# A change to a kernel

A Trainium2 kernel in raw Bass. Each change is traced through the code before it is run; then its result is given, and at the end why.

## The inputs

The reference program's inputs, by name, type and shape:

~~~text
x: float32 [16, 64, 256]
ctx_1024: float32 [16, 1601, 256]
L0_xattn_Wq: float32 [256, 1024]
L0_xattn_Wkv: float32 [256, 2048]
L0_xattn_Wo: float32 [1024, 256]
L0_xattn_ln_g: float32 [256]
L0_xattn_ln_b: float32 [256]
L0_attn_q_heads: float32 [256, 256]
L0_attn_k_heads: float32 [256, 256]
L0_attn_v_heads: float32 [256, 256]
L0_attn_output_proj: float32 [256, 256]
L0_ffn_Wgate: float32 [256, 8]
L0_ffn_bgate: float32 [8]
L0_ffn_W1: float32 [8, 256, 512]
L0_ffn_b1: float32 [8, 512]
L0_ffn_W2: float32 [8, 256, 512]
L0_ffn_b2: float32 [8, 512]
L0_ffn_Wg: float32 [8, 512, 512]
L0_ffn_bg: float32 [8, 512]
L0_ffn_Wl: float32 [8, 512, 512]
L0_ffn_bl: float32 [8, 512]
L0_ffn_W3: float32 [8, 512, 256]
L0_ffn_b3: float32 [8, 256]
~~~

## The kernel

This version passes the check below. Parts that the changes do not touch are left out, as marked.

~~~python
from contextlib import ExitStack
import concourse.bass as bass
from concourse import mybir
F32 = mybir.dt.float32
F32R = mybir.dt.float32r
U32 = mybir.dt.uint32
I32 = mybir.dt.int32
ALU = mybir.AluOpType
ACT = mybir.ActivationFunctionType
AX_X = mybir.AxisListType.X
P = 128
B, NQ, DIM = 16, 64, 256
NK = 1601
HEADS, DH = 16, 64
TOK = B * NQ
TT = TOK // P
DC = DIM // P
PAIRS = HEADS // 2
HALF = TOK // 2
UH = HEADS // 2
UQ = UH * NQ
UNITS = 2 * B
KT = -(-NK // P)
LAST = NK - (KT - 1) * P
# ... lines 25 to 31 stand in the diff
    if isinstance(value, int) and value <= 0:
        return
    eng.wait_ge(sem, value)
def rows(t):
    return LAST if t == KT - 1 else P
class LayerNorm:
    def __init__(self, nc, sb, ps, sem, tag, x, ident, halfpow, split, xn=None):
        self.nc, self.x, self.ident, self.halfpow, self.split = nc, x, ident, halfpow, split
        self.st = sb(f"{tag}_st", [P, TT, 6], F32)
        self.mv = sb(f"{tag}_mv", [P, TT, 2], F32)
        self.ve = sb(f"{tag}_ve", [P, TT], F32)
        self.rstd = sb(f"{tag}_rstd", [P, TT], F32)
        self.xn = sb(f"{tag}_xn", [P, TT, DIM], F32) if xn is None else xn
        if not split:
            self.hT = sb(f"{tag}_hT", [P, DC, TOK], F32)
        if split:
            self.hTh = sb(f"{tag}_hTh", [P, DC, TOK], F32R)
            self.hTl = sb(f"{tag}_hTl", [P, DC, TOK], F32R)
        self.ps = ps
        self.stats = sem(f"{tag}_stats")
        self.aggr = sem(f"{tag}_aggr")
        self.veps = sem(f"{tag}_veps")
        self.root = sem(f"{tag}_root")
        self.norm = sem(f"{tag}_norm")
        self.turned = sem(f"{tag}_turned")
        self.copied = sem(f"{tag}_copied")
        self.high = sem(f"{tag}_high")
        self.low = sem(f"{tag}_low")
# ... lines 60 to 81 left out
        for th in range(2):
# ... lines 83 to 89 left out
        for th in range(2):
# ... lines 91 to 95 left out
        for th in range(2):
# ... lines 97 to 100 left out
    def vector_low(self, v):
        for th in range(2):
            for c in range(DC):
                cols = slice(th * HALF, (th + 1) * HALF)
# ... lines 105 to 111 left out
def constants(nc, ident, ones, halfpow, res_x, x, zeroed, made, x_in):
    with nc.Block() as block:
        @block.gpsimd
        def _(pool):
# ... lines 116 to 119 left out
            pool.affine_select(out=ident[:, :], in_=ident[:, :], compare_op=ALU.not_equal, fill=1.0, base=0,
                               pattern=[[-1, P]], channel_multiplier=1).then_inc(made, 1)
# ... lines 122 to 128 left out
    def sem(name):
        kept.append(ctx.enter_context(nc.semaphore(name)))
        return kept[-1]
# ... lines 132 to 135 left out
class Context:
    def __init__(self, sb):
        self.raw = sb("raw", [P, KT, DIM], F32)
        self.nrm = sb("nrm", [P, KT, DIM], F32)
        self.st = sb("st", [P, KT, 6], F32)
        self.msum, self.mdif, self.vsum = (sb(n, [P, KT], F32) for n in ("msum", "mdif", "vsum"))
        self.ve, self.negmu = sb("ve", [P, KT], F32), sb("negmu", [P, KT], F32)
        self.rstd, self.shift = sb("rstd", [P, KT], F32), sb("shift", [P, KT], F32)
    def load(self, sp, ctx_in, n, t, arrived):
        sp.dma_start(self.raw[0:rows(t), t, :], ctx_in[n, t * P:t * P + rows(t), :]).then_inc(arrived, 16)
# ... lines 146 to 153 left out
    def vector_moments(self, v, c_mom, c_ve, before):
# ... lines 155 to 161 left out
        v.tensor_scalar(vsum[:, :], vsum[:, :], 1.0 / DIM, EPS, ALU.mult, ALU.add).then_inc(c_mom, 1)
        v.wait_ge(c_mom, 5 * before + 5)
        v.scalar_tensor_tensor(out=self.ve[:, :], in0=mdif[:, :], scalar=0.25, in1=vsum[:, :],
                               op0=ALU.mult, op1=ALU.add).then_inc(c_ve, 1)
    def pool_root(self, pool, halfpow, c_rstd, c_shift, before):
        pool.tensor_tensor(self.rstd[:, :], self.ve[:, :], halfpow[:, 0:KT], ALU.pow).then_inc(c_rstd, 1)
        pool.wait_ge(c_rstd, before + 1)
        pool.tensor_tensor(self.shift[:, :], self.negmu[:, :], self.rstd[:, :], ALU.mult).then_inc(c_shift, 1)
class Queries:
    def __init__(self, sb, sem):
        self.raw = sb("qr", [P, DC, UQ], F32)
        self.high = sb("qsh", [P, 2, DC, UQ], F32R)
        self.low = sb("qsl", [P, 2, DC, UQ], F32R)
        self.arrived, self.high_made, self.low_made = sem("q_in"), sem("qs_high"), sem("qs_low")
        self.stored = [sem(f"stored{n}") for n in range(STAGES)]
    def load(self, sp, QT, r, u):
        for c in range(DC):
            src = QT[u * PAIRS // 2:(u + 1) * PAIRS // 2, :, c, bass.ds(r, 1), :]
            sp.dma_start(self.raw[:, c, :].rearrange("p (k n) -> p k n", n=2 * NQ),
                         src.rearrange("k p a n -> p k (a n)")).then_inc(self.arrived, 16)
    def split_high(self, v, u, loads):
        v.wait_ge(self.arrived, 16 * DC * loads)
        v.tensor_copy(self.high[:, u], self.raw[:, :, :]).then_inc(self.high_made, 1)
    def split_low(self, v, u, loads):
# ... lines 186 to 191 stand in the diff
        sb = lambda n, s, d: ctx.enter_context(nc.sbuf_tensor(n, s, d))
        sem = collecting(nc, ctx, spent)
        bank = ctx.enter_context(nc.psum_tensor("q_banks", [P, 8, HALF], F32))
        ln = LayerNorm(nc, sb, bank[:, 0:4, :], sem, "ln1", res_x, ident, halfpow, True)
        wq = sb("wq", [P, DC, HEADS * DH], F32)
        wqh = sb("wqh", [P, DC, HEADS * DH], F32R)
        wql = sb("wql", [P, DC, HEADS * DH], F32R)
        wk = sb("wk", [P, PAIRS, DIM], F32)
        gain_row = sb("gain_row", [P, DIM], F32)
        wk_sum, wk_less = sb("wk_sum", [P, PAIRS], F32), sb("wk_less", [P, PAIRS], F32)
        wkh = sb("wkh", [P, PAIRS, DIM], F32R)
# ... lines 203 to 205 left out
        stage = sb("stage", [P, STAGES, 2, DC, B // 2, 2, NQ], F32)
        wq_in, wk_in = [sem(f"wq_in{j}") for j in range(CUTS)], [sem(f"wk_in{j}") for j in range(2)]
        wq_high, wq_low = sem("wq_high"), sem("wq_low")
        row_in, wk_scaled, wk_summed, wk_meaned = sem("row_in"), sem("wk_scaled"), sem("wk_summed"), sem("wk_meaned")
# ... lines 210 to 225 left out
        with nc.Block() as block:
# ... lines 227 to 341 left out
            def _(v):
# ... lines 343 to 361 left out
                def low_queries(p):
                    for th in range(2):
                        cols = slice(th * HALF, (th + 1) * HALF)
# ... lines 365 to 409 left out
SLOTS = 2 * KT
LAG = KT + 8
# ... lines 412 to 414 left out
class Step:
    def __init__(self, r, c):
        self.r, self.c = r, c
# ... lines 418 to 424 left out
    def unit(self, start):
        c = self.c - start
        if c % KT:
            return None
        r = self.r + c // SLOTS
        if isinstance(r, int) and not 0 <= r < B:
            return None
        return r, c % SLOTS // KT
# ... lines 433 to 454 left out
def clock(eng, step):
    for c in range(-2 * SLOTS, 2 * SLOTS):
        step(Step(0, c))
    with eng.Fori(2, B - 2) as r:
        for c in range(SLOTS):
            step(Step(r, c))
    for c in range(4 * SLOTS):
        step(Step(B - 2, c))
def spread(start):
    return lambda t: start + 5 * t // 3
def value_weights(cx):
    return cx.raw[:, 0:DC * HEADS * DH // DIM, :].rearrange("p a b -> p (a b)").rearrange(
        "p (c h d) -> p c h d", c=DC, h=HEADS)
def output_weights(cx):
# ... lines 469 to 486 stand in the diff
        top_col_s = sb("top_col_s", [P, 4], F32)
        turned, rnow = cx.turned, sb("rnow", [P, KT], F32)
        o = sb("o", [P, 2, DC, UQ], F32)
        score = ps("score", [P, 2, UQ])
        acc = ps("acc", [P, 2, DC, UQ])
        misc = ps("misc", [P, 2, 4, P])
# ... lines 493 to 499 stand in the diff
        q_low, stored = first.low_made, first.stored
        scored, copied, maxed = sem("scored"), sem("copied"), sem("maxed")
        top_turned, top_col, top_spread = sem("top_turned"), sem("top_col"), sem("top_spread")
        shifted, expd, p_high, p_low = sem("shifted"), sem("expd"), sem("p_high"), sem("p_low")
        counting = sem("counting")
        multiplied, drained = sem("multiplied"), sem("drained")
        slot = lambda r, u, t: SLOTS * r + KT * u + t
        unit = lambda r, u: 2 * r + u
        tile = lambda n, t: KT * n + t
        at_norm, at_high, at_low = spread(-12), spread(-11), spread(-10)
        at_turned = lambda g: at_high(TG * g) - 6
        at_raw = lambda t: spread(-11)(t) - SLOTS
        at_stats = lambda t: t - 27
        at_root = -14
        at_rows, at_rows_low = spread(LAG - KT + 1), spread(LAG - KT + 2)
        def begins(r):
# ... lines 516 to 521 stand in the diff
            @block.sync
            def _(sp):
                def step(k):
                    for n, t in later(k.context(at_raw)):
                        wait(sp, c_norm, tile(n - 2, t) + 1)
                        cx.load(sp, ctx_in, n, t, raw_in[t])
                    for n, g in later(k.groups(at_turned)):
                        wait(sp, t_low, tile(n - 1, min(TG * (g + 1), KT)))
                        cx.load_turned(sp, turned_in, turned_last, n, g, turned_arrived[g])
                    if fetched(f := k.unit(-9)):
                        r, u = f
                        if begins(r) and u == 1:
                            for i, landed in enumerate(stored):
                                sp.wait_ge(landed, 64 * len(range(i, PAIRS, STAGES)))
                        sp.wait_ge(q_low, unit(r, u))
                        first.load(sp, QT, r, u)
                    if (f := k.unit(KT + LAG + 1)):
                        r, u = f
                        sp.wait_ge(drained, unit(r, u) + 1)
                        for c in range(DC):
# ... lines 542 to 558 stand in the diff
                pool.memset(cl[:, :, 0:1].bitcast(F32), 0.0).then_inc(counting, 1)
                clear(pool, earlier)
                def step(k):
                    for n, _ in later([(n, 0) for n in k.batch(at_root)]):
                        pool.wait_ge(c_ve, 2 * n)
# ... lines 564 to 569 stand in the diff
                pe.wait_ge(counting, 2)
                def step(k):
                    if (f := k.back(0)):
                        r, u, t = f
                        if t == 0:
                            pe.wait_ge(q_low, unit(r, u) + 1)
                        if u == 0:
                            pe.wait_ge(t_low, tile(r, t) + 1)
                        wait(pe, copied, slot(r, u, t) - 1)
# ... lines 579 to 582 left out
                        m.then_inc(scored, 1)
                    if (f := k.back(LAG)):
                        r, u, t = f
                        if t == 0:
                            wait(pe, drained, unit(r, u) - 1)
                        if u == 0:
                            pe.wait_ge(r_low, tile(r, t) + 1)
                        pe.wait_ge(p_low, slot(r, u, t) + 1)
# ... lines 591 to 596 left out
                    if (f := k.unit(KT + 1)):
                        r, u = f
                        pe.wait_ge(maxed, (KT - 1) * (unit(r, u) + 1))
                        wait(pe, shifted, KT * (unit(r, u) - 1))
                        for q in range(4):
                            m = pe.transpose(misc[:, u, q, :], top[:, q * P:(q + 1) * P], ident[:, :])
                        m.then_inc(top_turned, 1)
                    if (f := k.unit(KT + 3)):
                        r, u = f
                        pe.wait_ge(top_col, unit(r, u) + 1)
# ... lines 607 to 612 stand in the diff
                def step(k):
                    for n in k.batch(0):
                        if not isinstance(n, int) or n > 0:
                            act.wait_ge(c_shift, n)
                        wait(act, copied, SLOTS * n)
                        act.activation(rnow[:, :], rstd[:, :], ACT.Copy).then_inc(rated, 1)
                    if (f := k.back(LAG - 2)):
                        r, u, t = f
                        n = rows(t)
                        act.wait_ge(expd, slot(r, u, t) + 1)
                        wait(act, multiplied, slot(r, u, t) - (RING - 2))
                        act.activation(ph[0:n, ring(t), :], s[0:n, u, t, :], ACT.Copy).then_inc(p_high, 1)
# ... lines 625 to 629 left out
                    for n, t in later(k.context(at_norm)):
                        act.wait_ge(c_shift, n)
                        wait(act, r_low, tile(n - 1, t) + 1)
                        m = rows(t)
                        act.activation(nrm[0:m, t, :], raw[0:m, t, :], ACT.Identity, bias=shift[0:m, t:t + 1],
                                       scale=rstd[0:m, t:t + 1]).then_inc(c_norm, 1)
                    if (f := k.back(0)):
                        r, u, t = f
                        n = rows(t)
                        act.wait_ge(scored, slot(r, u, t) + 1)
                        if begins(r) and u == 1 and t == 0:
                            for i, landed in enumerate(stored):
                                act.wait_ge(landed, 64 * len(range(i, PAIRS, STAGES)))
                        wait(act, p_low, slot(r - 1, u, t) + 1)
                        if u == 0 and t == 0:
                            act.wait_ge(rated, r + 1)
                        act.activation(s[0:n, u, t, :], score[0:n, slot(0, u, t) % 2, :], ACT.Copy,
                                       scale=rnow[0:n, t:t + 1]).then_inc(copied, 1)
                    for n, t in k.context(at_high):
                        g = t // TG
                        if isinstance(n, int) and n == 0:
                            act.wait_ge(turned0[g], 16)
                        else:
                            act.wait_ge(turned_arrived[g], 16 * n)
                        wait(act, scored, slot(n - 1, 1, t) + 1)
                        m = rows(t)
                        act.activation(th[:, t, :, 0:m], turned[:, t, :, 0:m], ACT.Copy).then_inc(t_high, 1)
                    if (f := k.unit(KT + LAG)):
                        r, u = f
# ... lines 659 to 664 stand in the diff
                def step(k):
                    if (f := k.unit(KT + 2)):
                        r, u = f
                        v.wait_ge(top_turned, unit(r, u) + 1)
                        wait(v, top_spread, unit(r, u))
                        v.tensor_reduce(top_col_s[:, :], misc[:, u], AX_X, ALU.max).then_inc(top_col, 1)
                    if (f := k.back(LAG - 4)):
                        r, u, t = f
                        n = rows(t)
                        if t == 0:
                            v.wait_ge(top_spread, unit(r, u) + 1)
                        v.tensor_tensor(s[0:n, u, t, :], s[0:n, u, t, :], misc[0:n, u], ALU.subtract
                                        ).then_inc(shifted, 1)
                    if (f := k.back(LAG - 1)):
# ... lines 679 to 681 left out
                        v.tensor_tensor(pl[0:n, ring(t), :], s[0:n, u, t, :], ph[0:n, ring(t), :].bitcast(F32),
                                        ALU.subtract).then_inc(p_low, 1)
                    if (f := k.back(1)):
                        r, u, t = f
                        n = rows(t)
                        if t == 1:
                            wait(v, top_turned, unit(r, u))
# ... lines 689 to 709 left out
                    for n, t in k.context(at_low):
                        m = rows(t)
                        v.wait_ge(t_high, tile(n, t) + 1)
                        v.tensor_tensor(tl[:, t, :, 0:m], turned[:, t, :, 0:m], th[:, t, :, 0:m].bitcast(F32),
                                        ALU.subtract).then_inc(t_low, 1)
                    for n, t in k.context(at_rows_low):
                        m = rows(t)
                        v.wait_ge(r_high, tile(n, t) + 1)
                        v.tensor_tensor(cl[0:m, t, 1:DIM], nrm[0:m, t, 1:DIM], ch[0:m, t, 1:DIM].bitcast(F32),
                                        ALU.subtract).then_inc(r_low, 1)
                    for n, t in k.context(at_rows):
                        m = rows(t)
# ... lines 722 to 807 stand in the diff
                        j = 2 * p + t
                        pe.wait_ge(at_in[j % ATS], 16 * (j // ATS + 1))
                        for c in range(DC):
                            for hh in range(2):
                                m = pe.matmul(pv[hh * DH:(hh + 1) * DH, t, :],
                                              wf[:, c, (2 * p + hh) * DH:(2 * p + hh + 1) * DH],
# ... lines 814 to 827 stand in the diff
                    if p + 1 < PAIRS:
                        values(p + 1)
                    if p == 0:
                        pe.wait_ge(wo_low, 1)
                    for i in range(TT):
                        if i % (TT // 2) == 0:
                            pe.wait_ge(v_low, 2 * p + i // (TT // 2) + 1)
                        w = slice(i * P, (i + 1) * P)
                        m = three_passes(pe, po[:, i, :], vh[:, p % 2, w], vl[:, p % 2, w], woh[:, p, :], wol[:, p, :],
                                         p == 0 and i % 2 == 0, p == PAIRS - 1, skip_group_check=True)
                        if p == PAIRS - 1:
                            m.then_inc(out_made, 1)
                        elif i == TT - 1:
# ... lines 841 to 852 stand in the diff
                        wait(act, v_scaled, 2 * p + t)
                        act.activation(iv[:, :], pi[:, t, :], ACT.Copy).then_inc(i_copied, 1)
                        act.wait_ge(v_scaled, 2 * p + t + 1)
                        if p >= 2:
# ... lines 857 to 876 stand in the diff
                        v.wait_ge(i_copied, 2 * p + t + 1)
                        v.wait_ge(v_made, 2 * p + t + 1)
                        wait(v, v_low, 2 * p + t)
                        v.tensor_tensor(vu[:, :], pv[:, t, :], iv[:, :], ALU.mult).then_inc(v_scaled, 1)
# ... lines 881 to 891 stand in the diff
def self_attention(nc, res_x, ident, halfpow, Wqkv, WoT, XG):
    with ExitStack() as ctx:
        sb = lambda n, s, d: ctx.enter_context(nc.sbuf_tensor(n, s, d))
        sem = lambda n: ctx.enter_context(nc.semaphore(n))
        bank = ctx.enter_context(nc.psum_tensor("s_banks", [P, 8, HALF], F32))
        ln = LayerNorm(nc, sb, bank[:, 0:4, :], sem, "ln2", res_x, ident, halfpow, False)
        w = sb("w_qkv", [P, 3, DC, DIM], F32)
        wo = sb("w_so", [P, DC, DIM], F32)
        qT = sb("s_qT", [P, DC, TOK], F32)
        vb = sb("s_vb", [P, B, SPAIRS, 2 * SD], F32)
# ... lines 902 to 912 left out
        w_in, wo_in, nil_set, cleared = sem("s_w_in"), sem("s_wo_in"), sem("s_nil_set"), sem("s_cleared")
        g1, g2, g3, cast, v_zero = sem("s_g1"), sem("s_g2"), sem("s_g3"), sem("s_cast"), sem("s_v_zero")
        q_made, q_copied, k_made, k_laid = sem("s_q_made"), sem("s_q_copied"), sem("s_k_made"), sem("s_k_laid")
        k_laid0, v_made, v_laid = sem("s_k_laid0"), sem("s_v_made"), sem("s_v_laid")
        scored, topped, shifted, expd, summed, inverted, normed = (
            sem("s_scored"), sem("s_topped"), sem("s_shifted"), sem("s_expd"), sem("s_summed"), sem("s_inverted"),
            sem("s_normed"))
        turned, a_copied, o_made, o_copied, y_made, added = (sem("s_turned"), sem("s_a_copied"), sem("s_o_made"),
# ... lines 921 to 923 left out
        with nc.Block() as block:
            @block.sync
            def _(sp):
# ... lines 927 to 930 left out
                flat = XG.rearrange("(p n m) d -> p n (m d)", p=P, n=pieces)
# ... lines 932 to 936 left out
            def _(pool):
# ... lines 938 to 941 left out
                pool.affine_select(out=mine8[:, :], in_=mine8[:, :], compare_op=ALU.is_ge, fill=0.0, base=0,
                                   pattern=[[-SD, 8]], channel_multiplier=1).then_inc(g2, 1)
                pool.affine_select(out=above[:, :], in_=above[:, :], compare_op=ALU.is_ge, fill=-1e30, base=0,
                                   pattern=[[-1, NQ]], channel_multiplier=1).then_inc(g2, 1)
                pool.affine_select(out=above2[:, :], in_=above2[:, :], compare_op=ALU.is_ge, fill=-1e30, base=-NQ,
                                   pattern=[[-1, NQ]], channel_multiplier=1).then_inc(g2, 1)
                pool.wait_ge(g2, 3)
                pool.affine_select(out=mine8[:, :], in_=mine8[:, :], compare_op=ALU.is_ge, fill=0.0, base=SD - 1,
                                   pattern=[[SD, 8]], channel_multiplier=-1).then_inc(g2, 1)
# ... lines 951 to 1127 left out
            def _(v):
# ... lines 1129 to 1148 left out
                def invert(i):
                    v.wait_ge(expd, i + 1)
                    if i >= 2:
                        v.wait_ge(inverted, i - 1)
                        v.wait_ge(normed, i - 1)
                    v.tensor_reduce(tot[:, i % 2], s[:, i % 4], AX_X, ALU.add).then_inc(summed, 1)
                    v.wait_ge(summed, i + 1)
                    v.reciprocal(inv[:, i % 2], tot[:, i % 2]).then_inc(inverted, 1)
# ... lines 1157 to 1172 left out
E, F = 8, 512
FC = F // P
TOP = 2
# ... lines 1176 to 1178 left out
BIASES = 4 * FC
def route(nc, res_x, ident, ones, halfpow, Wgate, bgate, xn, share, comb, place, placef, spots, owner, earlier):
    with ExitStack() as ctx:
        sb = lambda n, s, d: ctx.enter_context(nc.sbuf_tensor(n, s, d))
        ps = lambda n, s: ctx.enter_context(nc.psum_tensor(n, s, F32))
        sem = lambda n: ctx.enter_context(nc.semaphore(n))
# ... lines 1185 to 1189 left out
        before = sb("r_before", [P, P], F32)
# ... lines 1191 to 1205 left out
        ends = sb("r_ends", [P, 4, E], F32)
        base = sb("r_base", [P, E], F32)
# ... lines 1208 to 1222 left out
        at, n = {}, 0
# ... lines 1224 to 1351 left out
def experts(nc, res_x, ident, W1, W2, Wg, Wl, W3, Bias, b3, XG, YG, xn, share, comb, place, placef, spots, owner, out):
    with ExitStack() as ctx:
        sb = lambda n, s, d: ctx.enter_context(nc.sbuf_tensor(n, s, d))
        ps = lambda n, s: ctx.enter_context(nc.psum_tensor(n, s, F32))
        sem = lambda n: ctx.enter_context(nc.semaphore(n))
# ... lines 1357 to 1362 left out
        bias = sb("e_bias", [P, 2, BIASES], F32)
# ... lines 1364 to 1382 left out
        py = ps("py", [P, MT // P, DIM])
# ... lines 1384 to 1386 left out
        x_in, bx_in, bg_in = ([sem(f"e_{n}{b}") for b in range(2)] for n in ("x_in", "bx_in", "bg_in"))
# ... lines 1388 to 1390 left out
        turned, x_high, x_low = sem("e_turned"), sem("e_x_high"), sem("e_x_low")
# ... lines 1392 to 1417 left out
        with nc.Block() as block:
# ... lines 1419 to 1546 left out
            def _(act):
                def first(i):
# ... lines 1549 to 1575 left out
                def step(i, b, h):
# ... lines 1577 to 1580 left out
                    if on(i + 1):
                        for f in range(FC):
# ... lines 1583 to 1586 left out
                            act.activation(x1[:, f % 2, :], pp[:, f, 0, :], ACT.Identity,
                                           bias=bias[:, 1 - b, f:f + 1]).then_inc(x1_done, 1)
# ... lines 1589 to 1601 left out
                    if on(i):
                        for f in range(FC):
# ... lines 1604 to 1607 left out
                            act.activation(tanh[:, f % 2, :], pp[:, f, 0, :], ACT.Tanh, scale=0.5,
                                           bias=halfg[:, b, f:f + 1]).then_inc(tanh_done, 1)
                            act.activation(g[:, f % 2, :], pp[:, f, 0, :], ACT.Identity,
                                           bias=bias[:, b, 2 * FC + f:2 * FC + f + 1]).then_inc(g_done, 1)
# ... lines 1612 to 1621 left out
            def _(v):
                def first(i):
# ... lines 1624 to 1700 left out
    with ExitStack() as ctx:
        sem = lambda n: ctx.enter_context(nc.semaphore(n))
        got = ctx.enter_context(nc.sbuf_tensor("f_got", [P, TT, TOP, DIM], F32))
        half = ctx.enter_context(nc.sbuf_tensor("f_half", [P, TOP, TT], F32))
# ... lines 1705 to 1712 left out
        with nc.Block() as block:
# ... lines 1714 to 1752 left out
            def _(sp):
                sp.dma_start(b3s[:, :], b3).then_inc(b3_in, 16)
                to = out.rearrange("b q d -> (b q) d").rearrange("(i p) d -> p i d", p=P)
                for i in range(TT):
                    sp.wait_ge(mixed, TOP * (i + 1))
                    sp.dma_start(to[:, i, :], res_x[:, i, :]).then_inc(stored, 16)
                sp.wait_ge(stored, 16 * TT)
def layer(nc, x, ctx_in, turned_in, turned_last, g_row, Wq, WkT, Wv, Wo, ln_g, ln_b, Wqkv, WoT, Wgate, bgate, W1, W2, Wg, Wl, W3, Bias, b3, out):
    scratch = lambda n, s: nc.dram_tensor(n, s, F32, kind="Internal").ap()
    QT = scratch("queries_scratch", (PAIRS, P, DC, B, 2 * NQ))
    OT = scratch("outputs_scratch", (PAIRS, P, DC, B, 2 * NQ))
    IV = scratch("inverse_scratch", (PAIRS, B, 2 * NQ))
    XG = scratch("routed_scratch", (ROWS, DIM))
    YG = scratch("expert_scratch", (ROWS, DIM))
    with ExitStack() as ctx:
        sb = lambda n, s, d: ctx.enter_context(nc.sbuf_tensor(n, s, d))
        sem = lambda n: ctx.enter_context(nc.semaphore(n))
        ident, ones, halfpow = sb("ident", [P, P], F32), sb("ones", [P, P], F32), sb("halfpow", [P, 16], F32)
        res_x = sb("res_x", [P, TT, DIM], F32)
# ... lines 1772 to 1774 left out
        x_in = [sem(f"x_in{j}") for j in range(TT // 2)]
        constants(nc, ident, ones, halfpow, res_x, x, sem("zeroed"), sem("made"), x_in)
        spent, spent2, spent3 = [], [], []
        with ExitStack() as rows_ctx:
            cx = Context(lambda n, s, d: rows_ctx.enter_context(nc.sbuf_tensor(n, s, d)))
            gain = rows_ctx.enter_context(nc.sbuf_tensor("gain", [P, DC], F32))
# ... lines 1781 to 1792 stand in the diff
        xn = sb("xn", [P, TT, DIM], F32)
        route(nc, res_x, ident, ones, halfpow, Wgate, bgate, xn, share, comb, place, placef, spots, owner, spent3)
        experts(nc, res_x, ident, W1, W2, Wg, Wl, W3, Bias, b3, XG, YG, xn, share, comb, place, placef, spots, owner, out)
def kernel(x, ctx_1024, L0_xattn_Wq, L0_xattn_Wkv, L0_xattn_Wo, L0_xattn_ln_g, L0_xattn_ln_b, L0_attn_q_heads,
           L0_attn_k_heads, L0_attn_v_heads, L0_attn_output_proj, L0_ffn_Wgate, L0_ffn_bgate, L0_ffn_W1, L0_ffn_b1,
# ... lines 1798 to 1801 left out
    inner = HEADS * DH
    by_column = lambda a: np.ascontiguousarray(a.reshape(-1, P).T)
    turned = ctx_1024.transpose(0, 2, 1).reshape(B, DC, P, NK)
# ... lines 1805 to 1828 left out
~~~

## The check

Each version is built for the chip and then run in the instruction-level simulator with its race detector on. The run must end, and the outputs must be finite and agree with the reference within bounds. A version can fail by a data race, a semaphore race, a deadlock, NaN or inf, wrong values, a read of memory that it has not written, or a refusal by the build. The simulator fills memory that was never written with NaN and refuses most reads of bytes that still belong to an earlier tile.

## Change 1, to the kernel above

~~~diff
--- before.py
+++ after.py
@@ -25,7 +25,8 @@
 TG = 4
 GROUPS = -(-KT // TG)
 EPS = 1e-5
-STAGES, CUTS = 3, 4
+STAGES, CUTS, ATS = 3, 4, 4
+HELD = HEADS * DH + 2 * P + 16 + 2 * TOK + HALF + ATS * DC * HALF * 2
 ROWS_BEHIND = {(5, 1): (0, 3), (6, 0): (3, 6), (6, 1): (6, 9), (7, 0): (9, 11), (7, 1): (11, KT)}
 SCALE = DH ** -0.5
 def wait(eng, sem, value):
@@ -186,6 +187,46 @@
         v.wait_ge(self.high_made, loads)
         v.tensor_tensor(self.low[:, u], self.raw[:, :, :], self.high[:, u].bitcast(F32), ALU.subtract
                         ).then_inc(self.low_made, 1)
+class Outputs:
+    def __init__(self, sb, sem):
+        self.first_row = sb("first_row", [P, HEADS * DH], F32)
+        self.sums, self.inverse = sb("sums", [P, P], F32), sb("parts_of_one", [P, P], F32)
+        self.gain0 = sb("gain0", [P, 16], F32)
+        self.rows = sb("ir", [PAIRS, 2, TOK], F32)
+        self.whose = sb("whose_r", [PAIRS, PAIRS // 2, P], F32R)
+        self.at = sb("at", [P, ATS, DC, B // 2, P], F32)
+        self.weights_in, self.row_in, self.folded = sem("weights_in"), sem("row_in"), sem("folded")
+        self.ones_made, self.first_cut, self.both_cut = sem("ones_made"), sem("first_cut"), sem("both_cut")
+        self.whose_made, self.row_scaled = sem("whose_made"), sem("row_scaled")
+        self.bias_made, self.bias_set = sem("bias_made"), sem("bias_set")
+        self.sums_in, self.inverted = sem("sums_in"), sem("inverted")
+        self.parts_out, self.parts_in = sem("parts_out"), sem("parts_in")
+        self.at_in = [sem(f"at_in{a}") for a in range(ATS)]
+        self.landed = [sem("o_out0"), sem("o_out1")]
+    def load(self, sp, OT, j):
+        p, t = j // 2, j % 2
+        sp.dma_start(self.at[:, j % ATS], OT[p, :, :, t * B // 2:(t + 1) * B // 2, :]).then_inc(self.at_in[j % ATS], 16)
+    def load_sums(self, sp, OT, half):
+        for p in range(half * PAIRS // 2, (half + 1) * PAIRS // 2):
+            sp.dma_start(self.sums[p * B:(p + 1) * B, :], OT[p, 0, 0]).then_inc(self.sums_in, 16)
+    def invert(self, v, half):
+        w = slice(half * P // 2, (half + 1) * P // 2)
+        v.wait_ge(self.sums_in, 16 * PAIRS // 2 * (half + 1))
+        v.reciprocal(self.inverse[w, :], self.sums[w, :]).then_inc(self.inverted, 1)
+    def store_inverse(self, sp, IV, half):
+        w = slice(half * PAIRS // 2, (half + 1) * PAIRS // 2)
+        sp.wait_ge(self.inverted, half + 1)
+        sp.dma_start(IV[w].rearrange("k b n -> (k b) n"), self.inverse[half * P // 2:(half + 1) * P // 2, :]
+                     ).then_inc(self.parts_out, 16)
+    def load_rows(self, sp, IV, half):
+        sp.wait_ge(self.parts_out, 16 * (half + 1))
+        sp.wait_ge(self.whose_made, 1)
+        for p in range(PAIRS // 2):
+            for hh in range(2):
+                r = 2 * p + hh
+                sp.dma_start(self.rows[r:r + 1, half, :].rearrange("k (b t) -> k b t", t=NQ),
+                             IV[half * PAIRS // 2 + p:half * PAIRS // 2 + p + 1, :, hh * NQ:(hh + 1) * NQ]
+                             ).then_inc(self.parts_in, 16)
 def queries(nc, res_x, x_in, ident, halfpow, Wq, WkT, QT, ctx_in, turned_in, turned_last, cx, gain, bias, ln_g, ln_b,
             g_row, gb_in, turned0, first, spent):
     with ExitStack() as ctx:
@@ -469,18 +510,19 @@
     return cx.nrm[:, 0:PAIRS, :]
 def inverse_rows(cx):
     return cx.nrm[:, PAIRS:PAIRS + 2, :].rearrange("p a b -> p (a b)")
-def attend(nc, ident, halfpow, ctx_in, turned_in, turned_last, cx, QT, OT, Wv, Wo, weights_in, turned0, first, earlier, spent):
+def attend(nc, ident, halfpow, ctx_in, turned_in, turned_last, cx, QT, OT, IV, Wv, Wo, g_row, gain, bias, turned0, first, outs,
+           earlier, spent):
     with ExitStack() as ctx:
         sb = lambda n, s, d: ctx.enter_context(nc.sbuf_tensor(n, s, d))
         ps = lambda n, s: ctx.enter_context(nc.psum_tensor(n, s, F32))
         sem = collecting(nc, ctx, spent)
         raw, nrm, st, ve, negmu, rstd, shift = cx.raw, cx.nrm, cx.st, cx.ve, cx.negmu, cx.rstd, cx.shift
+        th = sb("th", [P, KT, DC, P], F32R)
+        tl = sb("tl", [P, KT, DC, P], F32R)
+        s = sb("s", [P, 2, KT, UQ], F32)
         ch = sb("ch", [P, KT, DIM], F32R)
         cl = sb("cl", [P, KT, DIM], F32R)
-        th = sb("th", [P, KT, DC, P], F32R)
-        tl = sb("tl", [P, KT, DC, P], F32R)
         qh, ql = first.high, first.low
-        s = sb("s", [P, 2, KT, UQ], F32)
         ph = sb("ph", [P, RING, UQ], F32R)
         pl = sb("pl", [P, RING, UQ], F32R)
         top = sb("top", [P, UQ], F32)
@@ -493,7 +535,7 @@
         raw_in = [sem(f"raw_in{t}") for t in range(KT)]
         turned_arrived = [sem(f"turned_in{g}") for g in range(GROUPS)]
         rated = sem("rated")
-        o_out = [sem("o_out0"), sem("o_out1")]
+        o_out, weights_in = outs.landed, outs.weights_in
         c_stats, c_mom, c_ve, c_rstd, c_shift = sem("c_stats"), sem("c_mom"), sem("c_ve"), sem("c_rstd"), sem("c_shift")
         c_norm = sem("c_norm")
         t_high, t_low, r_high, r_low = sem("t_high"), sem("t_low"), sem("r_high"), sem("r_low")
@@ -516,6 +558,8 @@
             return isinstance(r, int) and r == 0
         def fetched(f):
             return f and not (begins(f[0]) and f[1] == 0)
+        def ends(f, u):
+            return f and isinstance(f[0], int) and f == (B - 1, u)
         def later(found):
             return [f for f in found if not (isinstance(f[0], int) and f[0] == 0)]
         with nc.Block() as block:
@@ -542,17 +586,30 @@
                             dst = OT[u * PAIRS // 2:(u + 1) * PAIRS // 2, :, c, bass.ds(r, 1), :]
                             sp.dma_start(dst.rearrange("k p a n -> p k (a n)"),
                                          o[:, u, c, :].rearrange("p (k n) -> p k n", n=2 * NQ)).then_inc(o_out[u], 16)
-                        if isinstance(r, int) and r == B - 1 and u == 0:
-                            sp.wait_ge(c_norm, KT * (B - 1))
-                            sp.dma_start(value_weights(cx), Wv.rearrange("(c p) (h d) -> p c h d", p=P, d=DH)
-                                         ).then_inc(weights_in, 16)
-                            sp.wait_ge(r_low, KT * B)
-                            sp.dma_start(output_weights(cx), Wo.rearrange("(j p) d -> p j d", p=P)
-                                         ).then_inc(weights_in, 16)
+                    if ends(k.unit(KT + 1), 0):
+                        sp.wait_ge(c_norm, KT * (B - 1))
+                        sp.dma_start(value_weights(cx), Wv.rearrange("(c p) (h d) -> p c h d", p=P, d=DH)
+                                     ).then_inc(weights_in, 16)
+                    if ends(k.unit(KT + 2), 1):
+                        sp.wait_ge(scored, KT * UNITS)
+                        sp.dma_start(outs.first_row[:, :], Wv[0:1, :].broadcast_to([P, HEADS * DH])).then_inc(outs.row_in, 16)
+                        sp.dma_start(outs.gain0[:, 0:1], g_row.rearrange("(a d) -> a d", a=1)[:, 0:1].broadcast_to([P, 1])
+                                     ).then_inc(outs.row_in, 16)
+                        sp.wait_ge(r_low, KT * B)
+                        sp.dma_start(output_weights(cx), Wo.rearrange("(j p) d -> p j d", p=P)
+                                     ).then_inc(weights_in, 16)
+                    if ends(k.unit(KT + LAG + 2), 0):
+                        sp.wait_ge(o_out[0], 16 * DC * B)
+                        sp.wait_ge(p_low, SLOTS * B - KT)
+                        outs.load_sums(sp, OT, 0)
+                        for j in range(ATS):
+                            outs.load(sp, OT, j)
+                    if ends(k.unit(KT + LAG - 2), 1):
+                        outs.store_inverse(sp, IV, 0)
+                        outs.load_rows(sp, IV, 0)
                 clock(sp, step)
-                for u in range(2):
-                    sp.wait_ge(o_out[u], 16 * DC * B)
                 sp.wait_ge(weights_in, 32)
+                sp.wait_ge(outs.parts_in, 16 * PAIRS)
             @block.gpsimd
             def _(pool):
                 pool.memset(ch[:, :, 0:1].bitcast(F32), 1.0).then_inc(counting, 1)
@@ -564,6 +621,33 @@
                         wait(pool, c_norm, KT * (n - 1))
                         pool.wait_ge(rated, n)
                         cx.pool_root(pool, halfpow, c_rstd, c_shift, n - 1)
+                    if ends(k.unit(KT + 2), 1):
+                        fold()
+                def fold():
+                    picks = outs.rows[:, 0, 0:HALF]
+                    pool.wait_ge(scored, KT * UNITS)
+                    pool.memset(picks, 1.0).then_inc(outs.ones_made, 1)
+                    pool.wait_ge(outs.ones_made, 1)
+                    pool.affine_select(out=picks, in_=picks, compare_op=ALU.is_ge, fill=0.0, base=0,
+                                       pattern=[[1, HALF]], channel_multiplier=-DH).then_inc(outs.first_cut, 1)
+                    pool.wait_ge(outs.first_cut, 1)
+                    pool.affine_select(out=picks, in_=picks, compare_op=ALU.is_ge, fill=0.0, base=DH - 1,
+                                       pattern=[[-1, HALF]], channel_multiplier=DH).then_inc(outs.both_cut, 1)
+                    pool.wait_ge(outs.both_cut, 1)
+                    pool.tensor_copy(outs.whose[:, :, :], picks.rearrange("r (k j) -> r k j", k=PAIRS // 2)
+                                     ).then_inc(outs.whose_made, 1)
+                    flat = value_weights(cx).rearrange("p c h d -> p c (h d)")
+                    pool.wait_ge(outs.row_in, 32)
+                    pool.tensor_scalar(outs.first_row[:, :], outs.first_row[:, :], outs.gain0[:, 0:1], None, ALU.mult
+                                       ).then_inc(outs.row_scaled, 1)
+                    pool.wait_ge(outs.bias_made, 2)
+                    for c in range(DC):
+                        pool.tensor_scalar(flat[:, c, :], flat[:, c, :], gain[:, c:c + 1], None, ALU.mult
+                                           ).then_inc(outs.row_scaled, 1)
+                    for c in range(DC):
+                        pool.wait_ge(outs.row_scaled, c + 2)
+                        pool.tensor_tensor(flat[:, c, :], flat[:, c, :], outs.first_row[:, :], ALU.subtract
+                                           ).then_inc(outs.folded, 1)
                 clock(pool, step)
             @block.tensor
             def _(pe):
@@ -607,6 +691,15 @@
                         for q in range(4):
                             m = pe.transpose(misc[:, u, q, :], top_col_s[:, q:q + 1].broadcast_to([P, P]), ident[:, :])
                         m.then_inc(top_spread, 1)
+                    if ends(k.unit(KT + 3), 1):
+                        flat = value_weights(cx).rearrange("p c h d -> p c (h d)")
+                        pe.wait_ge(weights_in, 16)
+                        pe.wait_ge(copied, SLOTS * B)
+                        for n in range(2):
+                            for c in range(DC):
+                                m = pe.matmul(score[0:1, n, :], bias[:, c:c + 1], flat[:, c, n * UQ:(n + 1) * UQ],
+                                              start=c == 0, stop=c == DC - 1)
+                            m.then_inc(outs.bias_made, 1)
                 clock(pe, step)
             @block.scalar
             def _(act):
@@ -659,6 +752,10 @@
                         act.wait_ge(multiplied, KT * (unit(r, u) + 1))
                         wait(act, o_out[u], 16 * DC * r)
                         act.activation(o[:, u], acc[:, u], ACT.Copy).then_inc(drained, 1)
+                    if ends(k.unit(KT + LAG - 3), 1):
+                        act.wait_ge(outs.folded, DC)
+                        act.wait_ge(outs.bias_made, 2)
+                        act.activation(value_weights(cx).rearrange("p c h d -> p c (h d)")[0:1, 0, :], score[0:1, :, :], ACT.Copy).then_inc(outs.bias_set, 1)
                 clock(act, step)
             @block.vector
             def _(v):
@@ -722,86 +819,50 @@
                         wait(v, c_norm, tile(n - 1, t) + 1)
                         wait(v, multiplied, slot(n - 1, 1, t) + 1)
                         v.tensor_copy(ch[0:m, t, 1:DIM], nrm[0:m, t, 1:DIM]).then_inc(r_high, 1)
+                    if ends(k.unit(KT + LAG - 4), 1):
+                        outs.invert(v, 0)
                 clock(v, step)
-def project_out(nc, res_x, cx, gain, bias, ones, OT, IV, earlier, spent):
+def project_out(nc, res_x, cx, OT, IV, outs, earlier, spent):
     with ExitStack() as ctx:
         sb = lambda n, s, d: ctx.enter_context(nc.sbuf_tensor(n, s, d))
         ps = lambda n, s: ctx.enter_context(nc.psum_tensor(n, s, F32))
         sem = collecting(nc, ctx, spent)
-        wv, wo = value_weights(cx), output_weights(cx)
-        wf = sb("wf", [P, DC, HEADS * DH], F32)
+        wo, at, at_in = output_weights(cx), outs.at, outs.at_in
+        wf = value_weights(cx).rearrange("p c h d -> p c (h d)")
+        sb("held", [P, HELD], F32)
         woh = sb("woh", [P, PAIRS, DIM], F32R)
         wol = sb("wol", [P, PAIRS, DIM], F32R)
-        at = sb("at", [P, ATS, DC, B // 2, 2 * NQ], F32)
         vh = sb("vh", [P, 2, TOK], F32R)
         vl = sb("vl", [P, 2, TOK], F32R)
-        whose_r = sb("whose_r", [HEADS, PAIRS, 2 * DH], F32R)
-        sums, parts_of_one = sb("sums", [P, 2 * NQ], F32), sb("parts_of_one", [P, 2 * NQ], F32)
-        ir, irh, irl = sb("ir", [HEADS, TOK], F32), sb("irh", [HEADS, TOK], F32R), sb("irl", [HEADS, TOK], F32R)
+        irh, irl = sb("irh", [PAIRS, 2, TOK], F32R), sb("irl", [PAIRS, 2, TOK], F32R)
         vu, iv = sb("vu", [P, HALF], F32), inverse_rows(cx)
         pv = ps("pv", [P, 2, HALF])
         pi = ps("pi", [P, 2, HALF])
         po = ps("po", [P, TT, DIM])
-        ones_made, first_cut, both_cut, whose_made = sem("ones_made"), sem("first_cut"), sem("both_cut"), sem("whose_made")
-        sums_in, inverted, parts_out, parts_in = sem("sums_in"), sem("inverted"), sem("parts_out"), sem("parts_in")
         parts_high, parts_low = sem("parts_high"), sem("parts_low")
         i_made, i_copied, v_scaled = sem("i_made"), sem("i_copied"), sem("v_scaled")
         wo_high, wo_low = sem("wo_high"), sem("wo_low")
-        at_in = [sem(f"at_in{a}") for a in range(ATS)]
         v_made, v_high, v_low, out_made, added = (sem("v_made"), sem("v_high"), sem("v_low"), sem("out_made"),
                                                   sem("added"))
         out_used = sem("out_used")
-        first_made, bias_made, folded, bias_set = sem("first_made"), sem("bias_made"), sem("folded"), sem("bias_set")
-        flat = wv.rearrange("p c h d -> p c (h d)")
         with nc.Block() as block:
             @block.sync
             def _(sp):
-                for p in range(PAIRS):
-                    sp.dma_start(sums[p * B:(p + 1) * B, :], OT[p, 0, 0]).then_inc(sums_in, 16)
-                for p in range(PAIRS):
-                    for t in range(2):
-                        j = 2 * p + t
-                        if j == 2:
-                            sp.wait_ge(inverted, 1)
-                            sp.dma_start(IV.rearrange("k b n -> (k b) n"), parts_of_one[:, :]).then_inc(parts_out, 16)
-                            sp.wait_ge(parts_out, 16)
-                            sp.wait_ge(whose_made, 1)
-                            for hh in range(2):
-                                sp.dma_start(ir[hh * PAIRS:(hh + 1) * PAIRS, :].rearrange("k (b t) -> k b t", t=NQ),
-                                             IV[:, :, hh * NQ:(hh + 1) * NQ]).then_inc(parts_in, 16)
-                        if j >= ATS:
-                            sp.wait_ge(v_made, j - ATS + 1)
-                        sp.dma_start(at[:, j % ATS], OT[p, :, :, t * B // 2:(t + 1) * B // 2, :]
-                                     ).then_inc(at_in[j % ATS], 16)
+                sp.wait_ge(outs.landed[1], 16 * DC * B)
+                outs.load_sums(sp, OT, 1)
+                for j in range(ATS, 2 * PAIRS):
+                    if j == 6:
+                        outs.store_inverse(sp, IV, 1)
+                    if j == 8:
+                        outs.load_rows(sp, IV, 1)
+                    sp.wait_ge(v_made, j - ATS + 1)
+                    outs.load(sp, OT, j)
             @block.gpsimd
             def _(pool):
-                pool.memset(ir[:, :], 1.0).then_inc(ones_made, 1)
-                pool.wait_ge(ones_made, 1)
-                pool.affine_select(out=ir[:, :], in_=ir[:, :], compare_op=ALU.is_ge, fill=0.0, base=0,
-                                   pattern=[[1, HEADS * DH]], channel_multiplier=-DH).then_inc(first_cut, 1)
-                pool.wait_ge(first_cut, 1)
-                pool.affine_select(out=ir[:, :], in_=ir[:, :], compare_op=ALU.is_ge, fill=0.0, base=DH - 1,
-                                   pattern=[[-1, HEADS * DH]], channel_multiplier=DH).then_inc(both_cut, 1)
-                pool.wait_ge(both_cut, 1)
-                pool.tensor_copy(whose_r.rearrange("r k (h j) -> r h k j", h=2),
-                                 ir.rearrange("r (h k j) -> r h k j", h=2, k=PAIRS)).then_inc(whose_made, 1)
                 clear(pool, earlier)
             @block.tensor
             def _(pe):
-                for n in range(2):
-                    cols = slice(n * HALF, (n + 1) * HALF)
-                    pe.matmul(pv[:, n, :], gain[0:1, 0:1].broadcast_to([1, P]), flat[0:1, 0, cols],
-                              start=True, stop=True).then_inc(first_made, 1)
-                for n in range(2):
-                    cols = slice(n * HALF, (n + 1) * HALF)
-                    for c in range(DC):
-                        m = pe.matmul(po[0:1, 2 * n:2 * n + 2, :], bias[:, c:c + 1], flat[:, c, cols],
-                                      start=c == 0, stop=c == DC - 1)
-                    m.then_inc(bias_made, 1)
                 def values(p):
-                    if p == 0:
-                        pe.wait_ge(folded, 2 * DC)
-                        pe.wait_ge(bias_set, 1)
                     for t in range(2):
                         if p >= 1:
                             pe.wait_ge(v_scaled, 2 * (p - 1) + t + 1)
@@ -814,14 +875,15 @@
                                               at[:, j % ATS, c, :, hh * NQ:(hh + 1) * NQ],
                                               start=c == 0, stop=c == DC - 1)
                         m.then_inc(v_made, 1)
+                    half, k = p // (PAIRS // 2), p % (PAIRS // 2)
                     for t in range(2):
-                        if p == 0 and t == 0:
-                            pe.wait_ge(parts_low, 1)
+                        if k == 0 and t == 0:
+                            pe.wait_ge(parts_low, half + 1)
                         if p >= 1:
                             pe.wait_ge(i_copied, 2 * (p - 1) + t + 1)
                         cols = slice(t * HALF, (t + 1) * HALF)
-                        pe.matmul(pi[:, t, :], whose_r[:, p, :], irl[:, cols], start=True, stop=False)
-                        pe.matmul(pi[:, t, :], whose_r[:, p, :], irh[:, cols], start=False, stop=True
+                        pe.matmul(pi[:, t, :], outs.whose[:, k, :], irl[:, half, cols], start=True, stop=False)
+                        pe.matmul(pi[:, t, :], outs.whose[:, k, :], irh[:, half, cols], start=False, stop=True
                                   ).then_inc(i_made, 1)
                 values(0)
                 for p in range(PAIRS):
@@ -841,12 +903,11 @@
                             m.then_inc(out_used, 1)
             @block.scalar
             def _(act):
+                def high_parts(half):
+                    act.wait_ge(outs.parts_in, 16 * PAIRS * (half + 1))
+                    act.activation(irh[:, half, :], outs.rows[:, half, :], ACT.Copy).then_inc(parts_high, 1)
+                high_parts(0)
                 act.activation(woh[:, :, :], wo[:, :, :], ACT.Copy).then_inc(wo_high, 1)
-                act.wait_ge(folded, 2)
-                act.wait_ge(bias_made, 2)
-                act.activation(wf[0:1, 0, :], po[0:1, 0:4, :], ACT.Copy).then_inc(bias_set, 1)
-                act.wait_ge(parts_in, 32)
-                act.activation(irh[:, :], ir[:, :], ACT.Copy).then_inc(parts_high, 1)
                 for p in range(PAIRS):
                     for t in range(2):
                         act.wait_ge(i_made, 2 * p + t + 1)
@@ -857,20 +918,18 @@
                             act.wait_ge(out_used, p - 1)
                         act.activation(vh[:, p % 2, t * HALF:(t + 1) * HALF], vu[:, :], ACT.Copy
                                        ).then_inc(v_high, 1)
+                    if p == 2:
+                        high_parts(1)
             @block.vector
             def _(v):
-                for c in range(DC):
-                    for n in range(2):
-                        cols = slice(n * HALF, (n + 1) * HALF)
-                        v.wait_ge(first_made, n + 1)
-                        v.scalar_tensor_tensor(out=wf[:, c, cols], in0=flat[:, c, cols], scalar=gain[:, c:c + 1],
-                                               in1=pv[:, n, :], op0=ALU.mult, op1=ALU.subtract).then_inc(folded, 1)
-                v.wait_ge(sums_in, 16 * PAIRS)
-                v.reciprocal(parts_of_one[:, :], sums[:, :]).then_inc(inverted, 1)
+                def low_parts(half):
+                    v.wait_ge(parts_high, half + 1)
+                    v.tensor_tensor(irl[:, half, :], outs.rows[:, half, :], irh[:, half, :].bitcast(F32), ALU.subtract
+                                    ).then_inc(parts_low, 1)
+                low_parts(0)
+                outs.invert(v, 1)
                 v.wait_ge(wo_high, 1)
                 v.tensor_tensor(wol[:, :, :], wo[:, :, :], woh[:, :, :].bitcast(F32), ALU.subtract).then_inc(wo_low, 1)
-                v.wait_ge(parts_high, 1)
-                v.tensor_tensor(irl[:, :], ir[:, :], irh[:, :].bitcast(F32), ALU.subtract).then_inc(parts_low, 1)
                 for p in range(PAIRS):
                     for t in range(2):
                         cols = slice(t * HALF, (t + 1) * HALF)
@@ -881,11 +940,12 @@
                         v.wait_ge(v_high, 2 * p + t + 1)
                         v.tensor_tensor(vl[:, p % 2, cols], vu[:, :], vh[:, p % 2, cols].bitcast(F32),
                                         ALU.subtract).then_inc(v_low, 1)
+                    if p == 2:
+                        low_parts(1)
                 for i in range(TT):
                     v.wait_ge(out_made, (i | 1) + 1)
                     v.tensor_tensor(res_x[:, i, :], res_x[:, i, :], po[:, i, :], ALU.add).then_inc(added, 1)
                 v.wait_ge(added, TT)
-ATS = 4
 SH, SD = 16, 16
 SPAIRS = SH // 2
 SG = 4
@@ -1781,12 +1841,14 @@
             bias = rows_ctx.enter_context(nc.sbuf_tensor("bias", [P, DC], F32))
             turned0 = [sem(f"turned0_{g}") for g in range(GROUPS)]
             first = Queries(lambda n, s, d: rows_ctx.enter_context(nc.sbuf_tensor(n, s, d)), sem)
-            with nc.sbuf_tensor("turned", [P, KT, DC, P], F32) as cx.turned:
-                queries(nc, res_x, x_in, ident, halfpow, Wq, WkT, QT, ctx_in, turned_in, turned_last, cx, gain, bias,
-                        ln_g, ln_b, g_row, sem("gb_in"), turned0, first, spent)
-                attend(nc, ident, halfpow, ctx_in, turned_in, turned_last, cx, QT, OT, Wv, Wo, sem("weights_in"),
-                       turned0, first, spent, spent2)
-            project_out(nc, res_x, cx, gain, bias, ones, OT, IV, spent2, spent3)
+            cx.turned = rows_ctx.enter_context(nc.sbuf_tensor("turned", [P, KT, DC, P], F32))
+            queries(nc, res_x, x_in, ident, halfpow, Wq, WkT, QT, ctx_in, turned_in, turned_last, cx, gain, bias,
+                    ln_g, ln_b, g_row, sem("gb_in"), turned0, first, spent)
+            with ExitStack() as late:
+                outs = Outputs(lambda n, s, d: late.enter_context(nc.sbuf_tensor(n, s, d)), sem)
+            attend(nc, ident, halfpow, ctx_in, turned_in, turned_last, cx, QT, OT, IV, Wv, Wo, g_row, gain, bias, turned0, first,
+                   outs, spent, spent2)
+            project_out(nc, res_x, cx, OT, IV, outs, spent2, spent3)
         self_attention(nc, res_x, ident, halfpow, Wqkv, WoT, XG)
         comb = sb("comb", [P, TT, E], F32)
         placef, spots = sb("placef", [P, TOP, TT], F32), sb("spots", [P, MT], F32)
~~~

### Trace

1. The diff, hunk by hunk.
- Constants: `ATS` moves up; `HELD` is new.
- `Outputs`: SBUF buffers `first_row`, `sums`, `inverse`, `gain0`, `rows`, `whose`, `at`, with semaphores and DMA helpers.
- `attend` allocation: `th`, `tl`, `s` now come first; `o_out, weights_in = outs.landed, outs.weights_in`.
- SP: weight loads move earlier; loads of the first row, gain, sums, `at` and half-0 inverse rows are added; the final wait on `o_out` goes.
- Pool: `fold()` builds `whose` and folds `Wv` in `raw`.
- PE: bias matmuls into `score`. ACT: copies `score` to row 0 of the weights. DVE: `outs.invert(v, 0)`.
- `project_out`: uses the prepared data, with halves for the inverse and a `held` pad.
- `layer`: `turned` lives longer; `outs` is allocated in `late` and released before `attend`.

2. Layout of the overlay. `first_row` is 4096 bytes, `sums` and `inverse` 512 each, `gain0` 64, `rows` 8192, `whose` 2048, `at` 32768: 48192 bytes. `HELD` = 1024+256+16+2048+512+8192 = 12048 floats = 48192. In `attend`, `th` covers 0–13312, `tl` up to 26624 and `s` up to 79872. So `rows` ends at 13376, 64 bytes into `tl`; `whose` lies in `tl`; `at` covers 15424–48192, the rest of `tl` and `s[:, 0]` tiles 0 to 10. `held` keeps `project_out`'s own tensors off them.

3. Are `th` and `tl` dead when overwritten? SP waits `scored, KT * UNITS` = 416 before `first_row` and `gain0`, and `fold` waits the same before its memset. Slots number 26·16 = 416, so the last score matmul has read them. Closed.

4. Is `s[:, 0]` dead when `at` lands? `sp.wait_ge(p_low, SLOTS * B - KT)` is 403, the count after slot (15,0,12), whose `pl` subtraction reads `s` last. The `tl` part needs 416 scores: SP met that at c = 403+15 = 418, before c = 390+36 = 426 (LAG is 21). `o_out[0]` at 16·2·16 covers all half-0 stores. Closed.

5. Can the new waits form a cycle?
- c = 404: SP waits `c_norm` 195. The last norm is at 390+8 = 398 and needs nothing SP issues after 404.
- c = 418: SP waits `r_low` 208. DVE makes that at about 420, from `c_norm` and PE's multiplies of r = 14 (c ≤ 410), behind its wait for `top_spread` 32 from PE at 419.
- Pool's `fold` waits `row_in` 32, issued by SP ahead of its `r_low` wait, and `bias_made` 2 from PE at 403+16 = 419. PE there needs the `Wv` load from 404 and `copied` 416, from ACT at 415.
- DVE at 433 needs `sums_in` 64 (four DMAs, SP at 426). ACT at 434 needs `folded` 2. SP at 435 needs `inverted` 1.
All point backward; no cycle.

6. Are the weights in `raw` ordered? `raw` is read last by the norm, hence `c_norm` 195. PE reads `flat` for the bias; Pool rescales it only after `bias_made` 2, subtracts after `row_scaled` c+2, and ACT writes row 0 after `folded` 2. `score` is free by `copied` 416. The operands are a one-partition PSUM output per 512-column bank, Pool touching SBUF only, ACT reading PSUM. Closed.

7. Which increments satisfy the new shared-semaphore waits? `row_in` 32 takes both of its DMAs. `parts_in` takes eight per half, 128; SP ends `attend` with that wait before half 1. `sums_in` half 1 starts only after SP saw `inverted` 1. `at_in` is one per slot.

8. `weights_in` remains. At c = 404 SP issues `Wv` with `then_inc(weights_in, 16)`. At c = 418 it issues `Wo` with the same semaphore. At c = 419 PE does `pe.wait_ge(weights_in, 16)` and reads `flat`. The old code waited only for 32. Does SP know `Wv` has landed before issuing `Wo`? Between them it waits `scored` 416 and `r_low` 208, and neither depends on `weights_in`. Other SP stores and their semaphores do not either.

9. Does PE's wait come before `Wo` is issued by some chain? `r_low` 208 derives from `c_norm` and `multiplied` for r = 14, which PE issues around c = 410, and stands behind DVE's wait for `top_spread` 32, which PE issues at 419 just ahead of its `weights_in` wait. So `Wo` may be issued while PE has yet to wait, with `Wv` still in flight. The Trainium skill's page on DMA states that up to 16 engines each post a +1, that an issuing engine's DMAs do not complete in order, and that two DMAs in flight on one semaphore can satisfy a threshold before the first has fully landed. Thus 16 can be composed of 10 from `Wv` and 6 from `Wo`. Nothing closes this.

10. Does another line protect PE's read? `copied, SLOTS * B` concerns scores only. SP's `weights_in` 32 comes after `clock`. So the wait at 16 is ambiguous and the read of `flat` rests on it alone.

11. The remainder. SP no longer waits `o_out[1]` in `attend`; could `o[:, 1]` be overwritten while being stored? `project_out` adds 48192 + 6·8192 + 2048 = 99392 bytes, ending inside `cl` (93184–106496), and `o` is allocated after that. `sp.wait_ge(outs.landed[1], ...)` precedes the half-1 reads. In the `project_out` loop, half 1 is stored at j = 6 and loaded back at j = 8. PE's `values(4)` needs `parts_low` 2, which DVE makes after p = 2. `values(3)` needs at most j = 7, so this runs. `whose` row r = 2k+hh matches `r = 2 * p + hh`.

12. Weighing. Addresses, values and waits hold up, and no deadlock appears. The one fault is the wait for 16 on a semaphore with two DMAs unordered against each other and against the wait. It is structural on every schedule, although the early `Wv` load would in practice usually land first. The memory race on `flat` is a consequence of the same wait. Forecast: the detector reports a semaphore race on `weights_in`.

Verdict before the run: it fails with a semaphore race (chance of passing: 14 in 100).

### Result

The version read memory that it had not written, or went out of bounds.

~~~text
RuntimeError: Attempt to read data for sbuf tensor stage (id: 47) accessed memory that's potentially conflicting with
  - cl (line 516, 
~~~

## Trying a fix

The message, cut after line 516 (`cl`), says a read of `stage` met bytes given to `cl`. Moving `th`, `tl`, `s` first puts `ch` at 79872–93184 and `cl` at 93184–106496, exactly where `s[:, 1]` was. ACT writes that half only after waiting for `stored`. Pool's two opening memsets wait for nothing, so stores from `stage`, likely still in flight, lose their source. DVE's first `ch` copy (c = 9) also precedes ACT's wait (c = 13). The old order would put the `Outputs` overlay on live `ch` and `cl`, so the repair is to wait for all stores before Pool's and DVE's first writes there. Separately, steps 8 and 9 hold: `Wo` must wait for 16 on `weights_in`.

~~~diff
--- before.py
+++ after.py
@@ -597,4 +597,5 @@
                                      ).then_inc(outs.row_in, 16)
                         sp.wait_ge(r_low, KT * B)
+                        sp.wait_ge(weights_in, 16)
                         sp.dma_start(output_weights(cx), Wo.rearrange("(j p) d -> p j d", p=P)
                                      ).then_inc(weights_in, 16)
@@ -613,4 +614,6 @@
             @block.gpsimd
             def _(pool):
+                for i, landed in enumerate(first.stored):
+                    pool.wait_ge(landed, 64 * len(range(i, PAIRS, STAGES)))
                 pool.memset(ch[:, :, 0:1].bitcast(F32), 1.0).then_inc(counting, 1)
                 pool.memset(cl[:, :, 0:1].bitcast(F32), 0.0).then_inc(counting, 1)
@@ -819,4 +822,7 @@
                         wait(v, c_norm, tile(n - 1, t) + 1)
                         wait(v, multiplied, slot(n - 1, 1, t) + 1)
+                        if begins(n) and t == 0:
+                            for i, landed in enumerate(stored):
+                                v.wait_ge(landed, 64 * len(range(i, PAIRS, STAGES)))
                         v.tensor_copy(ch[0:m, t, 1:DIM], nrm[0:m, t, 1:DIM]).then_inc(r_high, 1)
                     if ends(k.unit(KT + LAG - 4), 1):
~~~

Both engines that first write `ch` and `cl` now wait for the final `stored` counts; `cl` subtractions follow through `r_high`. These are the counts SP and ACT already await, so no new cycle is expected although PE waits for `counting`. `Wo`'s increments now follow the 16 that PE counts. No space is added. The risk is a further fault in the long overlay that the early stop hid, or a left-out line using `stage` otherwise. Chance of passing: 77 in 100.

The patched version passed the check.

The run confirms that the patched version passes; it was not run on a chip. The patch cures the fault and keeps the new allocation order. It gives up overlap: PE waits for `counting`, so its first scores now follow the last `stage` stores, and `Wo` is issued after `Wv` has landed. DVE's added wait may repeat a chain through `copied` in lines left out. No run tested the DVE or `weights_in` hunk alone.

## Why change 1 failed

The rule, from the code and the Trainium skill's DMA page: the full count of its completion semaphore is what shows that a DMA is done, so its source may be written again. Before the change `ch` and `cl` lay at 0–26624, over the LayerNorm buffers and the start of `wq`. The stores from `stage` stand in lines left out; the message's read of `stage` and the `stored` waits point to them.

For `weights_in`, an increment that the wait does not count is safe when it is ordered after the wait, or after the increments that the wait counts; the ones from `Wo` were ordered after neither. Formerly 32 took in both loads. A chip could store overwritten queries too (not run).

The trace in hindsight. Step 2 stopped short: its offsets are right, but it used them only to compare `Outputs` with `th`, `tl` and `s`. No step visited `pool.memset(ch...` and `pool.memset(cl...` at their new addresses. Step 12's "Addresses, values and waits hold up" assumed every `queries` buffer was dead when `attend` began. Its "The one fault" is false, and its forecast of a semaphore race missed the fault that stopped the run. The `stored` waits, placed before the first write of `s[:, 1]`, showed that `stage` might still be read until then; step 11 even quoted `cl` as 93184–106496.

Step 5's "All point backward" is also loose: SP at 418 waits for an `r_low` made at about 420, and Pool's `fold` at 418 waits for a `bias_made` from 419, which is still no cycle.

Steps 8 to 10 hold on the shared `weights_in`, but the run stopped earlier, and the patched version closes that hazard in the same try. Whether the detector would have reported it was not run.

To carry over. When a change reorders allocations that reuse an earlier phase's space, compare each moved buffer's first write, opening memsets included, with the earlier phase's DMAs still in flight, and find the completion wait on that same engine or a chain to it.
